# A change to a kernel

A Trainium2 kernel in raw Bass. Each change is traced through the code before it is run; then its result is given, and at the end why.

## The inputs

The reference program's inputs, by name, type and shape:

~~~text
x: float32 [4, 256, 256]
ctx_1024: float32 [4, 256, 128]
L0_xattn_in_proj_w: float32 [256, 128]
L0_xattn_conv_w: float32 [256, 1, 4]
L0_xattn_conv_b: float32 [256]
L0_xattn_x_proj_w: float32 [40, 256]
L0_xattn_dt_proj_w: float32 [256, 8]
L0_xattn_dt_proj_b: float32 [256]
L0_xattn_A_log: float32 [256, 16]
L0_xattn_D: float32 [256]
L0_ffn_router_w: float32 [64, 256]
L0_ffn_w_gate: float32 [64, 128, 256]
L0_ffn_w_up: float32 [64, 128, 256]
L0_ffn_w_down: float32 [64, 256, 128]
~~~

## The kernel

This version passes the check below. Parts that the changes do not touch are left out, as marked.

~~~python
from contextlib import ExitStack
import numpy as np
import concourse.bass as bass
from concourse import mybir
F32 = mybir.dt.float32
BF16 = mybir.dt.bfloat16
U32 = mybir.dt.uint32
ALU = mybir.AluOpType
ACT = mybir.ActivationFunctionType
AX_X = mybir.AxisListType.X
P = 128
NB, L, DM, DI = 4, 256, 128, 256
H = 256
NS, KC, R = 16, 4, 8
E, TOPK, I = 64, 8, 128
C2 = DI // P
T = NB * L
NT = T // P
# ... lines 19 to 26 stand in the diff
SLOTS = E * CAP
OVER = SLOTS + E * T
# ... lines 29 to 35 stand in the diff
    for j in range(2 * NS):
        for part in range(3):
            sel[32 * part + j, j, :] = 1
# ... lines 39 to 49 left out
def program(nc, d, out):
    with ExitStack() as ctx:
        def sb(name, shape, dt=F32):
            return ctx.enter_context(nc.sbuf_tensor(name, shape, dt))
        def sem(name):
            return ctx.enter_context(nc.semaphore(name))
        ps = ctx.enter_context(nc.psum_tensor("ps", [P, 8, 512], F32))
        ps_b = [ps[:, 2 * q:2 * q + 2, :].rearrange("p a f -> p (a f)") for q in range(2)]
        ps_c, ps_y, ps_prep, ps_post = (ps[:, k, :] for k in (4, 5, 6, 7))
        slots = nc.dram_tensor("slots", (OVER, ROW), F32, kind="Internal").ap()
        sums = [nc.dram_tensor(f"sums{q}", (T + CAP, H), F32, kind="Internal").ap() for q in range(2)]
        sel = sb("sel", [96, 2 * NS, P], BF16)
        tri = sb("tri", [P, 2, P], BF16)
        ident = sb("ident", [P, P])
        place = sb("place", [P, 2, C2 * E])
        ctx_pad = sb("ctx_pad", [P, NB, L + KC - 1])
        in_proj = sb("in_proj", [P, C2, DM])
        vecs = sb("vecs", [P, C2, KC + 3 + NS])
        xp_w = sb("xp_w", [P, C2, 104])
        dt_w = sb("dt_w", [104, DI])
# ... lines 70 to 76 stand in the diff
        x2 = sb("x2", [P, NT, H])
# ... lines 78 to 89 stand in the diff
        dt_ln = sb("dt_ln", [P, C2, L])
        dt_t = sb("dt_t", [P, C2, L])
        dt = sb("dt", [P, 2, C2, L])
        du = sb("du", [P, 2, C2, L])
        dA = sb("dA", [P, 2, HN, L])
# ... lines 95 to 115 stand in the diff
        inv_sum = sb("inv_sum", [P, C2])
        top = sb("top", [P, C2, TOPK])
        rest = sb("rest", [P, C2, E])
# ... lines 119 to 121 left out
        r_key = sb("r_key", [P, C2 * E])
        key_top = sb("key_top", [P, C2, TOPK])
        slot_of = sb("slot_of", [P, NT, TOPK], U32)
# ... lines 125 to 136 stand in the diff
        fill_made, fill_done = sem("fill_made"), sem("fill_done")
        id_made = sem("id_made")
# ... lines 139 to 154 stand in the diff
            sem(n) for n in ("yg_ready", "yT_ready", "x2_stats", "h_ready", "hT_psum", "hT_ready", "logits_ready"))
        max_ready, ex_ready, mask_ready, rank_ready, rank_used, place_ready = (
            sem(n) for n in ("max_ready", "ex_ready", "mask_ready", "rank_ready", "rank_used", "place_ready"))
        weights_ready = sem("weights_ready")
        sent = sem("sent")
        count_ready, flag_ready = sem("count_ready"), sem("flag_ready")
        w_loaded = [sem(f"w_loaded{i}") for i in range(RING)]
        xs_loaded = [sem(f"xs_loaded{i}") for i in range(RING)]
        added = [sem(f"added{i}") for i in range(RING)]
        xT_psum, xT_ready, gu_ready, sg_ready, mid_ready, y_ready, y_scaled, ws_ready = (
            sem(n) for n in ("xT_psum", "xT_ready", "gu_ready", "sg_ready", "mid_ready", "y_ready", "y_scaled", "ws_ready"))
        s_back, total_ready, s_out = [sem(f"s_back{i}") for i in range(2)], sem("total_ready"), sem("s_out")
        dn_w = [sem(f"dn_w{i}") for i in range(2)]
        dn_g, dn_s, dn_m, dn_y, dn_acc = (sem(n) for n in ("dn_g", "dn_s", "dn_m", "dn_y", "dn_acc"))
        CB, DTB, DD, AL = KC, KC + 1, KC + 2, KC + 3
        expert_w = d["w_all"]
        slot_view = slots[0:SLOTS, :].rearrange("(e p j) f -> e p j f", p=HALF, j=2)
        out_rows = out.rearrange("b l h -> (b l) h").rearrange("(t p) h -> p t h", p=P)
        x_rows = d["x"].rearrange("b l h -> (b l) h").rearrange("(t p) h -> p t h", p=P)
        def step_of(s):
            return s // SPB, (s // 2) % C2, s % 2
        block = ctx.enter_context(nc.Block())
        @block.sync
        def _(sp):
# ... lines 179 to 189 stand in the diff
            sp.wait_ge(fill_made, 2)
            for q in range(4):
                n = E // 4
                src = fill[:].rearrange("p j f -> p (j f)").unsqueeze(1).to_broadcast([HALF, n, 2 * ROW])
                sp.dma_start(slot_view[q * n:(q + 1) * n].rearrange("e p j f -> p e (j f)"),
                             src).then_inc(fill_done, 16)
            for s in range(2):
                sp.dma_start(sums[s].rearrange("(r p) h -> p r h", p=64),
                             fill[0:64, 0, 0:H].unsqueeze(1).to_broadcast([64, (T + CAP) // 64, H]),
                             ).then_inc(fill_done, 16)
            for i in range(RING):
                sp.dma_start(w_ring[:, i, :], expert_w[i]).then_inc(w_loaded[i], 16)
# ... lines 202 to 206 left out
            def load(e, i, g):
# ... lines 208 to 212 left out
                src = slot_view[bass.ds(e, 1)] if g is not None else slot_view[e:e + 1]
# ... lines 214 to 219 left out
            for i in range(RING):
                sp.wait_ge(added[i], 32 * (E // RING))
            for q in range(2):
                for s in range(2):
                    src = sums[s][q * (T // 2):(q + 1) * (T // 2), :].rearrange("(t p) h -> p t h", p=P)
                    sp.dma_start(back[q][:, s], src).then_inc(s_back[q], 16)
            for q in range(2):
                sp.wait_ge(total_ready, q + 1)
                sp.dma_start(out_rows[:, q * (NT // 2):(q + 1) * (NT // 2), :],
                             x2[:, q * (NT // 2):(q + 1) * (NT // 2), :]).then_inc(s_out, 16)
# ... lines 230 to 260 stand in the diff
                pe.wait_ge(bc_ready, b + 1)
# ... lines 262 to 270 stand in the diff
                    if b * HN + g >= 1:
# ... lines 272 to 281 stand in the diff
                pe.wait_ge(hc_dve, s + 1)
                for n in range(HN):
                    mm = pe.matmul(ps_y[:, c * L:(c + 1) * L], ident[:], hs[:, s % 2, n, :],
                                   start=(h == 0 and n == 0), stop=(h == 1 and n == HN - 1))
                mm.then_inc(y_added, 1)
            def turn_y(b):
# ... lines 288 to 293 stand in the diff
                                          yg[:, c, lc * P:(lc + 1) * P], ident[:])
                mm.then_inc(yT_ready, 1)
            def turn_h(b):
                pe.wait_ge(h_ready, b + 1)
                for lc in range(C2):
                    for c in range(C2):
                        mm = pe.transpose(ps_post[:, c * L + lc * P:c * L + (lc + 1) * P],
                                          rows[:, 2 * b + lc, c * P:(c + 1) * P], ident[:])
                mm.then_inc(hT_psum, 1)
            def router(b):
                pe.wait_ge(hT_ready, b + 1)
                for lc in range(C2):
                    for c in range(C2):
                        mm = pe.matmul(ps_post[:, lc * E:(lc + 1) * E],
                                       hT[:, c, lc * P:(lc + 1) * P], rt_w[:, c, :],
                                       start=(c == 0), stop=(c == C2 - 1))
                mm.then_inc(logits_ready, 1)
            def ranks(b):
                pe.wait_ge(mask_ready, b + 1)
                strict, ones = tri[:, 0, :], tri[:, 1, :]
                for lc in range(C2):
                    o = ps_post[:, 256 + lc * E:256 + (lc + 1) * E]
                    pe.matmul(o, strict, mask[:, lc, :], start=True, stop=False)
                    mm = pe.matmul(o, ones, seen[:], start=False, stop=(lc == 0))
                    if lc:
# ... lines 319 to 358 stand in the diff
            ranks(NB - 1)
            pe.wait_ge(place_ready, NB)
            pe.matmul(ps_post[:, 0:E], tri[:, 1, :], seen[:], start=True, stop=True).then_inc(count_ready, 1)
            def turn(e, i, g):
# ... lines 363 to 365 left out
                for j in range(2):
                    for c in range(C2):
                        mm = pe.transpose(ps[:, i % 2, c * CAP + j * HALF:c * CAP + (j + 1) * HALF],
                                          xs[:, i, j, c * P:(c + 1) * P], ident[0:HALF, 0:HALF])
                mm.then_inc(xT_psum, 1)
            def gate_up(e, i, g):
# ... lines 372 to 375 left out
                for m in range(2):
                    for c in range(C2):
                        w = w_ring[:, i, (m * C2 + c) * I:(m * C2 + c + 1) * I]
                        mm = pe.matmul(ps[:, 2 + i % 2, m * 256:m * 256 + CAP], w, xT[:, i % 2, c, :],
                                       start=(c == 0), stop=(c == C2 - 1))
                mm.then_inc(gu_ready, 1)
            def down(e, i, g):
# ... lines 383 to 385 left out
                for j in range(2):
                    mm = pe.matmul(ps[0:HALF, 4 + i % 2, j * H:(j + 1) * H],
# ... lines 388 to 404 left out
            down(E - 2, RING - 2, E // RING - 1)
            down(E - 1, RING - 1, E // RING - 1)
        @block.scalar
# ... lines 408 to 448 stand in the diff
                act.activation(dt_ln[:], dt_e[:], ACT.Ln, bias=1.0).then_inc(soft_ready, 1)
            def decay(s):
                b, c, h = step_of(s)
                act.wait_ge(dt_ready, 2 * b + 1)
                if s == 0:
                    act.wait_ge(edges, 1)
                    act.wait_ge(a_ready, 1)
                if s >= 2:
                    act.wait_ge(scan_done, s - 1)
                for n in range(HN):
# ... lines 459 to 474 stand in the diff
                act.wait_ge(done, 2 * b + 1)
                act.activation(rstd[:], rstd[:], ACT.Exp, scale=-0.5).then_inc(done, 1)
            def norm_h(b):
                act.wait_ge(x2_stats, b + 1)
                for lc in range(C2):
                    last = act.activation(rows[:, 2 * b + lc, 0:H], x2[:, 2 * b + lc, :], ACT.Identity,
                                          bias=nmr2[:, lc, :], scale=rstd2[:, lc, :])
                last.then_inc(h_ready, 1)
                act.wait_ge(hT_psum, b + 1)
                act.activation(hT[:], ps_post.rearrange("p (c l) -> p c l", c=C2),
                               ACT.Copy).then_inc(hT_ready, 1)
            def exp_router(b):
                act.wait_ge(max_ready, b + 1)
                for lc in range(C2):
                    last = act.activation(ex[:, lc, :], ps_post[:, lc * E:(lc + 1) * E], ACT.Exp,
                                          bias=neg_max[:, lc:lc + 1], accum_out=ex_sum[:, lc:lc + 1])
# ... lines 491 to 534 stand in the diff
            def silu_gate(e, i, g):
                act.wait_ge(gu_ready, e + 1)
                if not (isinstance(e, int) and e < 2):
                    act.wait_ge(mid_ready, e - 1)
                act.activation(sg[:, i % 2, :], ps[:, 2 + i % 2, 0:CAP], ACT.Silu).then_inc(sg_ready, 1)
            def scale_y(e, i, g):
                act.wait_ge(y_ready, e + 1)
                act.wait_ge(ws_ready, e + 1)
                if not (isinstance(g, int) and g == 0):
                    act.wait_ge(added[i], 32 * g)
                for j in range(2):
                    last = act.activation(y_sb[:, i, j, :], ps[0:HALF, 4 + i % 2, j * H:(j + 1) * H],
# ... lines 547 to 557 left out
                    scale_y(e - 1, (i - 1) % RING, g if i >= 1 else g - 1)
            scale_y(E - 1, RING - 1, E // RING - 1)
        @block.gpsimd
# ... lines 561 to 589 stand in the diff
                    pool.wait_ge(place_ready, b + 1)
                    pool.wait_ge(weights_ready, b + 1)
                    if b == 0:
                        pool.wait_ge(fill_done, 16 * 6)
                        pool.wait_ge(id_made, 1)
                for k in range(lo, hi):
                    t = 2 * b + k // TOPK
                    pool.indirect_dma_start(
                        slots, bass.IndirectOffsetOnAxis(slot_of[:, t, k % TOPK:k % TOPK + 1], 0),
                        rows[:, t, :], None).then_inc(sent, 16)
            soft(0)
            for s in range(STEPS):
# ... lines 602 to 612 stand in the diff
                pool.wait_ge(y_scaled, e + 1)
# ... lines 614 to 620 stand in the diff
                        y_sb[:, i, j, :], None, compute_op=ALU.add).then_inc(added[i], 16)
            for e in range(RING):
# ... lines 623 to 627 left out
        def _(dve):
            seq = [0]
            def link(ins):
# ... lines 631 to 660 stand in the diff
            def scales(mv, var, rstd, newton, nmr):
                link(dve.tensor_tensor(newton[:], rstd[:], rstd[:], ALU.mult))
                link(dve.tensor_tensor(newton[:], newton[:], var[:], ALU.mult))
# ... lines 664 to 683 stand in the diff
                for q in range(2):
                    dve.wait_ge(b_ready, 2 * s + q + 1)
                    ins = dve.tensor_tensor(
                        dBu[:, 4 * q:4 * q + 4, :], ps_b[q].rearrange("p (n l) -> p n l", n=4),
                        du[:, b % 2, c, :].unsqueeze(1).to_broadcast([P, 4, L]), ALU.mult)
                    ins.then_inc(b_used, 1)
# ... lines 690 to 693 left out
                dve.tensor_tensor_scan(
                    hs[:, s % 2].rearrange("p n l -> p (n l)"), dA[:, s % 2].rearrange("p n l -> p (n l)"),
                    dBu[:].rearrange("p n l -> p (n l)"), 0.0, ALU.mult, ALU.add).then_inc(scan_done, 1)
            def times_c(s):
# ... lines 698 to 714 stand in the diff
                link(dve.tensor_tensor(tiles, ps_post.rearrange("p (t h) -> p t h", h=H),
                                       x_sb[:, 2 * b:2 * b + 2, :], ALU.add))
                if b >= 1:
                    dve.wait_ge(h_ready, b)
                stats(tiles, st2, mv2, var2).then_inc(x2_var, 1)
            def residual_scales(b):
                dve.wait_ge(x2_root, 2 * b + 2)
                scales(mv2, var2, rstd2, newton2, nmr2).then_inc(x2_stats, 1)
            def router_max(b):
                dve.wait_ge(logits_ready, b + 1)
                if b >= 1:
                    dve.wait_ge(ex_ready, b)
                dve.tensor_reduce(neg_max[:], ps_post[:, 0:C2 * E].rearrange("p (t e) -> p t e", e=E), AX_X,
                                  ALU.max, negate=True).then_inc(max_ready, 1)
            def choose(b):
                dve.wait_ge(ex_ready, b + 1)
                for t in range(C2):
                    ins = dve.max(top[:, t, :], ex[:, t, :])
                link(ins)
                for t in range(C2):
                    ins = dve.match_replace(rest[:, t, :], top[:, t, :], ex[:, t, :], -1.0)
# ... lines 736 to 745 left out
            def places(b):
                dve.wait_ge(rank_ready, b + 1)
                rank = ps_post[:, 256:256 + C2 * E]
                dve.scalar_tensor_tensor(r_over[:], rank, float(CAP), place[:, 0, :], ALU.is_ge, ALU.mult)
                dve.scalar_tensor_tensor(r_key[:], rank, -1.0, place[:, 1, :], ALU.mult,
                                         ALU.add).then_inc(rank_used, 1)
                dve.wait_ge(rank_used, b + 1)
                link(dve.tensor_tensor(r_key[:], r_key[:], r_over[:], ALU.subtract))
                link(dve.tensor_tensor(r_key[:], r_key[:], mask[:].rearrange("p t e -> p (t e)"), ALU.mult))
                for t in range(C2):
                    ins = dve.max(key_top[:, t, :], r_key[:, t * E:(t + 1) * E])
                link(ins)
                for t in range(C2):
                    link(dve.tensor_tensor(seen[:], seen[:], mask[:, t, :], ALU.add))
                dve.tensor_scalar(slot_of[:, 2 * b:2 * b + 2, :], key_top[:], -1.0, float(KEY), ALU.mult,
                                  ALU.add).then_inc(place_ready, 1)
            dve.memset(fill[:, :, 0:ROW - 1], 0.0).then_inc(fill_made, 1)
            dve.memset(dA[:, :, :, 0:1], 0.0).then_inc(edges, 1)
            link(dve.memset(seen[:], 0.0))
            dve.wait_ge(s_small, 32)
            for c in range(C2):
                for k in range(KC):
# ... lines 768 to 804 stand in the diff
            router_max(NB - 1)
            choose(NB - 1)
            places(NB - 1)
            dve.wait_ge(count_ready, 1)
            link(dve.tensor_reduce(count[:], ps_post[:, 0:E], AX_X, ALU.max))
# ... lines 810 to 847 left out
    bc = xp[:, R:]
# ... lines 849 to 876 left out
~~~

## The check

Each version is built for the chip and then run in the instruction-level simulator with its race detector on. The run must end, and the outputs must be finite and agree with the reference within bounds. A version can fail by a data race, a semaphore race, a deadlock, NaN or inf, wrong values, a read of memory that it has not written, or a refusal by the build. The simulator fills memory that was never written with NaN and refuses most reads of bytes that still belong to an earlier tile.

## Change 1, to the kernel above

~~~diff
--- before.py
+++ after.py
@@ -19,8 +19,10 @@
 HN = NS // 2
 STEPS = NB * C2 * 2
 SPB = C2 * 2
-POOL_N = 4
 LN_EPS = 1e-5
+C_GROUPS = (0, 1, 3, 6, NS // 2)
+CONV_BANK = (4, 5, 2, 3)
+XDBL_BANK = (6, 7, 5, 6)
 CAP = 192
 HALF = CAP // 2
 ROW = H + E + 1
@@ -29,7 +31,9 @@
 KEY = 1 << 17
 SPARE = T
 WROW = 2 * C2 * I + H
-RING = 4
+RING = 8
+def pool_states(s):
+    return 6 if s < SPB + 2 else 4
 def consts():
     import ml_dtypes
     sel = np.zeros((96, 2 * NS, P), np.float32)
@@ -70,7 +74,6 @@
         rt_w = sb("rt_w", [P, C2, E])
         scaled = sb("scaled", [P, C2, KC, DM])
         conv_w = sb("conv_w", [P, C2, KC, P])
-        neg_cb = sb("neg_cb", [P, C2, 1])
         a_exp = sb("a_exp", [P, C2, NS])
         a_neg = sb("a_neg", [P, C2, NS])
         x_sb = sb("x_sb", [P, NT, H])
@@ -78,12 +81,10 @@
         rows = sb("rows", [P, NT, ROW])
         hT = sb("hT", [P, C2, L])
         fill = sb("fill", [HALF, 2, ROW])
-        v = sb("v", [P, C2, L])
-        en = sb("en", [P, C2, L])
-        u = sb("u", [P, 2, C2, L])
-        bc = sb("bc", [96, 2, L], BF16)
+        u = sb("u", [P, NB, C2, L])
+        bc = sb("bc", [96, NB, L], BF16)
         bc_rest = sb("bc_rest", [96, L])
-        dt_low = sb("dt_low", [104, L])
+        dt_low = sb("dt_low", [104, NB, L])
         dt_pos = sb("dt_pos", [P, C2, L])
         dt_abs = sb("dt_abs", [P, C2, L])
         dt_e = sb("dt_e", [P, C2, L])
@@ -95,21 +96,20 @@
         dBu = sb("dBu", [P, HN, L])
         hs = sb("hs", [P, 2, HN, L])
         c_sb = sb("c_sb", [P, 2, NS, L])
-        st = sb("st", [P, C2, 6])
-        mv = sb("mv", [P, C2, 2])
-        rstd = sb("rstd", [P, C2, 1])
-        nmr = sb("nmr", [P, C2, 1])
-        var = sb("var", [P, C2, 1])
-        newton = sb("newton", [P, C2, 1])
-        var2 = sb("var2", [P, C2, 1])
-        newton2 = sb("newton2", [P, C2, 1])
-        zn = sb("zn", [P, C2, L])
-        gz = sb("gz", [P, 2, C2, L])
+        st = sb("st", [P, NT, 6])
+        mv = sb("mv", [P, NT, 2])
+        var = sb("var", [P, NT, 1])
+        rstd = sb("rstd", [P, NT, 1])
+        newton = sb("newton", [P, NT, 1])
+        nmr = sb("nmr", [P, NT, 1])
+        gz = sb("gz", [P, NB, C2, L])
         yg = sb("yg", [P, C2, L])
         st2 = sb("st2", [P, C2, 6])
         mv2 = sb("mv2", [P, C2, 2])
         rstd2 = sb("rstd2", [P, C2, 1])
         nmr2 = sb("nmr2", [P, C2, 1])
+        var2 = sb("var2", [P, C2, 1])
+        newton2 = sb("newton2", [P, C2, 1])
         neg_max = sb("neg_max", [P, C2])
         ex = sb("ex", [P, C2, E])
         ex_sum = sb("ex_sum", [P, C2])
@@ -125,12 +125,13 @@
         count = sb("count", [P, 1])
         flag = sb("flag", [P, 1], U32)
         w_ring = sb("w_ring", [P, RING, WROW])
-        xs = sb("xs", [HALF, RING, 2, ROW])
+        xs = c_sb[0:HALF].rearrange("p a n l -> p (a n l)")[:, 0:RING * 2 * ROW].rearrange(
+            "p (i j f) -> p i j f", i=RING, j=2)
         xT = sb("xT", [P, 2, C2, CAP])
         w_slot = sb("w_slot", [HALF, RING, 2])
         sg = sb("sg", [P, 2, CAP])
         mid = sb("mid", [P, 2, CAP])
-        y_sb = sb("y_sb", [HALF, RING, 2, H])
+        y_sb = hs[0:HALF].rearrange("p a n l -> p (a n l)").rearrange("p (i j h) -> p i j h", i=RING, j=2)
         back = [dA[:, q].rearrange("p n l -> p (n l)").rearrange("p (s t h) -> p s t h", s=2, h=H)
                 for q in range(2)]
         s_ctx, s_small, s_const, s_x = (sem(n) for n in ("s_ctx", "s_small", "s_const", "s_x"))
@@ -139,16 +140,17 @@
         edges = sem("edges")
         dve_seq = sem("dve_seq")
         scaled_ready, taps_ready, conv_w_ready = sem("scaled_ready"), sem("taps_ready"), sem("conv_w_ready")
-        act_small, a_ready = sem("act_small"), sem("a_ready")
-        xc_ready, v_ready, u_ready = sem("xc_ready"), sem("v_ready"), sem("u_ready")
+        act_seq, a_ready, s_ident = sem("act_seq"), sem("a_ready"), sem("s_ident")
+        xc_ready, u_ready = sem("xc_ready"), sem("u_ready")
         xdbl_ready, low_ready, bc_ready, dtv_ready = (
             sem(n) for n in ("xdbl_ready", "low_ready", "bc_ready", "dtv_ready"))
-        act_soft, soft_ready, pool_seq, dt_ready = (
-            sem(n) for n in ("act_soft", "soft_ready", "pool_seq", "dt_ready"))
+        act_soft, soft_used, soft_ready, pool_seq, dt_ready = (
+            sem(n) for n in ("act_soft", "soft_used", "soft_ready", "pool_seq", "dt_ready"))
         dA_ready, scan_done = sem("dA_ready"), sem("scan_done")
         b_ready, b_used, c_ready, c_copied = sem("b_ready"), sem("b_used"), sem("c_ready"), sem("c_copied")
         hc_pool, hc_dve, y_added = sem("hc_pool"), sem("hc_dve"), sem("y_added")
-        z_stats, zn_ready, ez_ready, gz_ready = (sem(n) for n in ("z_stats", "zn_ready", "ez_ready", "gz_ready"))
+        z_stats, gz_ready = sem("z_stats"), sem("gz_ready")
+        e1_ready = sem("e1_ready")
         z_var, z_root, x2_var, x2_root = (
             sem(n) for n in ("z_var", "z_root", "x2_var", "x2_root"))
         yg_ready, yT_ready, x2_stats, h_ready, hT_psum, hT_ready, logits_ready = (
@@ -179,11 +181,11 @@
             for name, tile in (("in_proj", in_proj), ("vecs", vecs)):
                 sp.dma_start(tile[:], d[name]).then_inc(s_small, 16)
             sp.dma_start(ctx_pad[:], d["ctxT"]).then_inc(s_ctx, 16)
-            sp.dma_start(ident[:], d["c_ident"]).then_inc(s_const, 16)
+            sp.dma_start(ident[:], d["c_ident"]).then_inc(s_ident, 16)
+            sp.dma_start(x_sb[:], x_rows).then_inc(s_x, 16)
             sp.dma_start(xp_w[:], d["xp_w"]).then_inc(s_const, 16)
             sp.dma_start(dt_w[96:104, :], d["dt_wT"]).then_inc(s_const, 16)
             sp.dma_start(sel[:], d["c_sel"].rearrange("k (j m) -> k j m", m=P)).then_inc(s_const, 16)
-            sp.dma_start(x_sb[:], x_rows).then_inc(s_x, 16)
             sp.dma_start(rt_w[:], d["rt_w"]).then_inc(s_const, 16)
             sp.dma_start(tri[:], d["c_tri"].rearrange("p (a m) -> p a m", a=2)).then_inc(s_const, 16)
             sp.dma_start(place[:], d["c_place"].rearrange("p (a m) -> p a m", a=2)).then_inc(s_const, 16)
@@ -230,31 +232,35 @@
             sp.wait_ge(s_out, 32)
         @block.tensor
         def _(pe):
+            def bank_of(b):
+                return ps[:, CONV_BANK[b], :]
             def prep_x(b):
-                if b == 0:
-                    pe.wait_ge(conv_w_ready, 2)
-                    pe.wait_ge(s_ctx, 16)
-                if b >= 1:
-                    pe.wait_ge(soft_ready, b)
                 for c in range(C2):
                     for k in range(KC):
-                        mm = pe.matmul(ps_prep[:, c * L:(c + 1) * L], conv_w[:, c, k, :],
+                        mm = pe.matmul(bank_of(b)[:, c * L:(c + 1) * L], conv_w[:, c, k, :],
                                        ctx_pad[:, b, k:k + L], start=(k == 0), stop=(k == KC - 1))
                 mm.then_inc(xc_ready, 1)
             def prep_bc(b):
                 pe.wait_ge(u_ready, b + 1)
                 if b == 0:
-                    pe.wait_ge(s_const, 16 * 7)
+                    pe.wait_ge(s_const, 16 * 6)
+                if b == 3:
+                    pe.wait_ge(bc_ready, 1)
+                    pe.wait_ge(low_ready, 1)
+                o = ps[0:104, XDBL_BANK[b], 0:L]
                 for c in range(C2):
-                    mm = pe.matmul(ps_prep[0:104, 0:L], xp_w[:, c, :], u[:, b % 2, c, :],
-                                   start=(c == 0), stop=(c == C2 - 1))
+                    mm = pe.matmul(o, xp_w[:, c, :], u[:, b, c, :], start=(c == 0), stop=(c == C2 - 1))
                 mm.then_inc(xdbl_ready, 1)
             def prep_dt(b):
-                pe.wait_ge(low_ready, b + 1)
-                pe.wait_ge(bc_ready, b + 1)
+                if b == 0:
+                    pe.wait_ge(low_ready, 1)
+                elif b == 1:
+                    pe.wait_ge(low_ready, NB)
+                    pe.wait_ge(bc_ready, NB)
+                o = ps[:, 0, :] if b == 0 else ps_prep
                 for c in range(C2):
-                    mm = pe.matmul(ps_prep[:, c * L:(c + 1) * L], dt_w[96:96 + R, c * P:(c + 1) * P],
-                                   dt_low[96:96 + R, :], start=True, stop=True)
+                    mm = pe.matmul(o[:, c * L:(c + 1) * L], dt_w[96:96 + R, c * P:(c + 1) * P],
+                                   dt_low[96:96 + R, b, :], start=True, stop=True)
                 mm.then_inc(dtv_ready, 1)
             def spread_b(s):
                 b, c, h = step_of(s)
@@ -262,9 +268,13 @@
                 for q in range(2):
                     if s >= 1:
                         pe.wait_ge(b_used, 2 * (s - 1) + q + 1)
+                    elif q == 0:
+                        pe.wait_ge(soft_used, 1)
+                    else:
+                        pe.wait_ge(u_ready, NB)
                     for k in range(4):
                         mm = pe.matmul(ps_b[q][:, k * L:(k + 1) * L], sel[:, h * HN + 4 * q + k, :],
-                                       bc[:, b % 2, :], start=True, stop=True)
+                                       bc[:, b, :], start=True, stop=True)
                     mm.then_inc(b_ready, 1)
             def spread_c(b, n0, n1):
                 for g in range(n0, n1):
@@ -272,10 +282,13 @@
                         pe.wait_ge(c_copied, b * HN + g)
                     for k in range(2):
                         mm = pe.matmul(ps_c[:, k * L:(k + 1) * L], sel[:, NS + 2 * g + k, :],
-                                       bc[:, b % 2, :], start=True, stop=True)
+                                       bc[:, b, :], start=True, stop=True)
                     mm.then_inc(c_ready, 1)
             def add_states(s):
                 b, c, h = step_of(s)
+                if s == 0:
+                    pe.wait_ge(bc_ready, 3)
+                    pe.wait_ge(low_ready, 3)
                 if c == 0 and h == 0 and b >= 1:
                     pe.wait_ge(yg_ready, b)
                 pe.wait_ge(hc_pool, s + 1)
@@ -288,6 +301,9 @@
                 pe.wait_ge(yg_ready, b + 1)
                 if b >= 1:
                     pe.wait_ge(rank_used, b)
+                else:
+                    pe.wait_ge(low_ready, NB)
+                    pe.wait_ge(bc_ready, NB)
                 for c in range(C2):
                     for lc in range(C2):
                         mm = pe.transpose(ps_post[:, lc * H + c * P:lc * H + (c + 1) * P],
@@ -319,40 +335,46 @@
                         mm = pe.matmul(o, ones, mask[:, 0, :], start=False, stop=True)
                 mm.then_inc(rank_ready, 1)
             pe.wait_ge(scaled_ready, 2)
-            pe.wait_ge(s_const, 16 * 7)
+            pe.wait_ge(s_ident, 16)
             for c in range(C2):
                 for k in range(KC):
                     mm = pe.transpose(ps[:, 6 + c, k * P:(k + 1) * P], scaled[:, c, k, :], ident[:])
                 mm.then_inc(taps_ready, 1)
+            pe.wait_ge(conv_w_ready, 2)
+            pe.wait_ge(s_ctx, 16)
             prep_x(0)
+            prep_x(1)
             prep_bc(0)
+            prep_x(2)
+            prep_x(3)
             prep_dt(0)
+            for b in range(1, NB):
+                prep_bc(b)
             spread_b(0)
+            pe.wait_ge(u_ready, 1)
             spread_c(0, 0, HN)
             for s in range(STEPS):
                 b, c, h = step_of(s)
                 k = s % SPB
+                if s + 1 < STEPS:
+                    spread_b(s + 1)
+                if b >= 1 and k == 0:
+                    pass
                 if k == 0 and b + 1 < NB:
-                    prep_x(b + 1)
-                if s + 1 < STEPS:
-                    if k == SPB - 1:
-                        pass
-                    spread_b(s + 1)
-                if k == 1 and b + 1 < NB:
-                    prep_bc(b + 1)
+                    prep_dt(b + 1)
+                if b >= 1 and k == 1:
+                    turn_h(b - 1)
                 if b >= 1 and k == 2:
-                    turn_h(b - 1)
-                if k == 2 and b + 1 < NB:
-                    prep_dt(b + 1)
-                if b >= 1 and k == 2:
+                    ranks(b - 1)
+                if b + 1 < NB:
+                    spread_c(b + 1, C_GROUPS[k], C_GROUPS[k] + 1 if k else 0)
+                add_states(s)
+                if b + 1 < NB:
+                    spread_c(b + 1, C_GROUPS[k] + 1 if k else 0, C_GROUPS[k + 1])
+                if b >= 1 and k == 0:
+                    turn_y(b - 1)
+                if b >= 1 and k == 1:
                     router(b - 1)
-                if k >= 2 and b + 1 < NB:
-                    spread_c(b + 1, (k - 2) * HN // 2, (k - 1) * HN // 2)
-                if b >= 1 and k == 1:
-                    turn_y(b - 1)
-                if b >= 1 and k == 3:
-                    ranks(b - 1)
-                add_states(s)
             turn_y(NB - 1)
             turn_h(NB - 1)
             router(NB - 1)
@@ -408,41 +430,43 @@
         def _(act):
             def copy_c(b, n0, n1):
                 for g in range(n0, n1):
-                    if g == n0 and b >= 2:
+                    if g == 0 and b >= 2:
                         act.wait_ge(hc_pool, SPB * (b - 1))
                         act.wait_ge(hc_dve, SPB * (b - 1))
                     act.wait_ge(c_ready, b * HN + g + 1)
                     act.activation(c_sb[:, b % 2, 2 * g:2 * g + 2, :].rearrange("p n l -> p (n l)"),
                                    ps_c, ACT.Copy).then_inc(c_copied, 1)
-            def prep_v(b):
+            def silu_u(b):
                 act.wait_ge(xc_ready, b + 1)
-                if b >= 1:
-                    act.wait_ge(u_ready, b)
-                else:
-                    act.wait_ge(act_small, 1)
                 for c in range(C2):
-                    act.activation(v[:, c, :], ps_prep[:, c * L:(c + 1) * L], ACT.Identity,
-                                   bias=vecs[:, c, CB:CB + 1])
+                    last = act.activation(u[:, b, c, :], ps[:, CONV_BANK[b], c * L:(c + 1) * L], ACT.Silu,
+                                          bias=vecs[:, c, CB:CB + 1])
+                last.then_inc(u_ready, 1)
+            def silu_z(b):
+                if b == 0:
+                    act.wait_ge(z_stats, 1)
                 for c in range(C2):
-                    last = act.activation(en[:, c, :], ps_prep[:, c * L:(c + 1) * L], ACT.Exp,
-                                          bias=neg_cb[:, c, :], scale=-1.0)
-                last.then_inc(v_ready, 1)
+                    t = 2 * b + c
+                    last = act.activation(gz[:, b, c, :], x_sb[:, t, :], ACT.Silu, bias=nmr[:, t, :],
+                                          scale=rstd[:, t, :])
+                last.then_inc(gz_ready, 1)
             def prep_low(b):
                 act.wait_ge(xdbl_ready, b + 1)
-                if b >= 1:
-                    act.wait_ge(dtv_ready, b)
-                act.activation(dt_low[96:96 + R, :], ps_prep[96:96 + R, 0:L], ACT.Copy).then_inc(low_ready, 1)
+                act.activation(dt_low[96:96 + R, b, :], ps[96:96 + R, XDBL_BANK[b], 0:L],
+                               ACT.Copy).then_inc(low_ready, 1)
             def prep_soft(b):
                 act.wait_ge(dtv_ready, b + 1)
                 if b >= 1:
                     act.wait_ge(dt_ready, 2 * b)
+                src = ps[:, 0, :] if b == 0 else ps_prep
                 for c in range(C2):
-                    act.activation(dt_abs[:, c, :], ps_prep[:, c * L:(c + 1) * L], ACT.Abs,
-                                   bias=vecs[:, c, DTB:DTB + 1])
-                for c in range(C2):
-                    last = act.activation(dt_pos[:, c, :], ps_prep[:, c * L:(c + 1) * L], ACT.Relu,
+                    last = act.activation(dt_abs[:, c, :], src[:, c * L:(c + 1) * L], ACT.Abs,
                                           bias=vecs[:, c, DTB:DTB + 1])
                 last.then_inc(act_soft, 1)
+                for c in range(C2):
+                    last = act.activation(dt_pos[:, c, :], src[:, c * L:(c + 1) * L], ACT.Relu,
+                                          bias=vecs[:, c, DTB:DTB + 1])
+                last.then_inc(soft_used, 1)
                 act.wait_ge(act_soft, 2 * b + 1)
                 act.activation(dt_e[:], dt_abs[:], ACT.Exp, scale=-1.0).then_inc(act_soft, 1)
                 act.wait_ge(act_soft, 2 * b + 2)
@@ -459,16 +483,6 @@
                     last = act.activation(dA[:, s % 2, n, 1:L], dt[:, b % 2, c, 1:L], ACT.Exp,
                                           scale=a_neg[:, c, h * HN + n:h * HN + n + 1])
                 last.then_inc(dA_ready, 1)
-            def gate_z(b):
-                act.wait_ge(z_stats, b + 1)
-                if b >= 1:
-                    act.wait_ge(gz_ready, b)
-                for c in range(C2):
-                    last = act.activation(zn[:, c, :], x_sb[:, 2 * b + c, :], ACT.Identity,
-                                          bias=nmr[:, c, :], scale=rstd[:, c, :])
-                last.then_inc(zn_ready, 1)
-                act.wait_ge(zn_ready, b + 1)
-                act.activation(gz[:, b % 2], zn[:], ACT.Exp, scale=-1.0).then_inc(ez_ready, 1)
             def root(var, rstd, ready, done, b):
                 act.wait_ge(ready, b + 1)
                 act.activation(rstd[:], var[:], ACT.Ln).then_inc(done, 1)
@@ -491,44 +505,44 @@
                 last.then_inc(ex_ready, 1)
             act.preload_act_table_set("natural_log_exp_and_others")
             act.wait_ge(s_small, 32)
-            act.activation(a_exp[:], vecs[:, :, AL:AL + NS], ACT.Exp)
-            act.activation(neg_cb[:], vecs[:, :, CB:CB + 1], ACT.Copy, scale=-1.0).then_inc(act_small, 1)
-            act.wait_ge(act_small, 1)
+            act.activation(a_exp[:], vecs[:, :, AL:AL + NS], ACT.Exp).then_inc(act_seq, 1)
+            act.wait_ge(act_seq, 1)
             act.activation(a_neg[:], a_exp[:], ACT.Copy, scale=-1.0).then_inc(a_ready, 1)
-            act.wait_ge(a_ready, 1)
             for c in range(C2):
                 act.wait_ge(taps_ready, c + 1)
                 act.activation(conv_w[:, c].rearrange("p k m -> p (k m)"), ps[:, 6 + c, :],
                                ACT.Copy).then_inc(conv_w_ready, 1)
-            prep_v(0)
             root(var, rstd, z_var, z_root, 0)
+            silu_u(0)
             prep_low(0)
+            for b in range(1, NB):
+                silu_u(b)
+            for b in range(NB):
+                silu_z(b)
             prep_soft(0)
+            for b in range(1, NB):
+                prep_low(b)
             copy_c(0, 0, 2)
             decay(0)
             copy_c(0, 2, HN)
-            gate_z(0)
             for s in range(STEPS):
                 b, c, h = step_of(s)
                 k = s % SPB
+                if s + 1 < STEPS and k < 3:
+                    decay(s + 1)
+                if b + 1 < NB:
+                    copy_c(b + 1, C_GROUPS[k], C_GROUPS[k] + 1 if k else 0)
                 if k == 0 and b + 1 < NB:
-                    prep_v(b + 1)
-                if k == 1 and b + 1 < NB:
-                    root(var, rstd, z_var, z_root, b + 1)
-                    prep_low(b + 1)
-                if k == 2 and b + 1 < NB:
                     prep_soft(b + 1)
-                if s + 1 < STEPS:
+                if b >= 1 and k == 0:
+                    root(var2, rstd2, x2_var, x2_root, b - 1)
+                if b >= 1 and k == 1:
+                    norm_h(b - 1)
+                    exp_router(b - 1)
+                if b + 1 < NB:
+                    copy_c(b + 1, C_GROUPS[k] + 1 if k else 0, C_GROUPS[k + 1])
+                if s + 1 < STEPS and k == 3:
                     decay(s + 1)
-                if k >= 2 and b + 1 < NB:
-                    copy_c(b + 1, (k - 2) * HN // 2, (k - 1) * HN // 2)
-                if k == 3 and b + 1 < NB:
-                    gate_z(b + 1)
-                if b >= 1 and k == 1:
-                    root(var2, rstd2, x2_var, x2_root, b - 1)
-                    norm_h(b - 1)
-                if b >= 1 and k == 2:
-                    exp_router(b - 1)
             root(var2, rstd2, x2_var, x2_root, NB - 1)
             norm_h(NB - 1)
             exp_router(NB - 1)
@@ -561,29 +575,25 @@
         def _(pool):
             pool.iota(fill[:, :, ROW - 1].bitcast(U32), [[1, 2]], base=SPARE, channel_multiplier=2).then_inc(fill_made, 1)
             pool.iota(rows[:, :, ROW - 1].bitcast(U32), [[P, NT]], base=0, channel_multiplier=1).then_inc(id_made, 1)
-            n_seq = [0]
             def soft(b):
                 pool.wait_ge(soft_ready, b + 1)
-                pool.tensor_scalar(dt_t[:], dt_e[:], 1.0, -1.0, ALU.add, ALU.add).then_inc(pool_seq, 1)
-                pool.wait_ge(pool_seq, 4 * b + 1)
+                pool.wait_ge(e1_ready, b + 1)
                 pool.tensor_tensor(dt_t[:], dt_e[:], dt_t[:], ALU.subtract).then_inc(pool_seq, 1)
-                pool.wait_ge(pool_seq, 4 * b + 2)
+                pool.wait_ge(pool_seq, 2 * b + 1)
                 pool.tensor_tensor(dt_t[:], dt_ln[:], dt_t[:], ALU.add).then_inc(pool_seq, 1)
-                pool.wait_ge(pool_seq, 4 * b + 3)
+                pool.wait_ge(pool_seq, 2 * b + 2)
                 if b >= 2:
                     pool.wait_ge(scan_done, SPB * (b - 1))
                 pool.tensor_tensor(dt[:, b % 2], dt_pos[:], dt_t[:], ALU.add).then_inc(dt_ready, 1)
                 pool.wait_ge(dt_ready, 2 * b + 1)
-                pool.wait_ge(u_ready, b + 1)
-                pool.tensor_tensor(du[:, b % 2], dt[:, b % 2], u[:, b % 2], ALU.mult).then_inc(dt_ready, 1)
-                n_seq[0] += 1
-                pool.tensor_copy(dt_t[:, 0, 0:1], dt_e[:, 0, 0:1]).then_inc(pool_seq, 1)
+                pool.tensor_tensor(du[:, b % 2], dt[:, b % 2], u[:, b], ALU.mult).then_inc(dt_ready, 1)
             def times_c(s):
                 b, c, h = step_of(s)
                 pool.wait_ge(scan_done, s + 1)
                 pool.wait_ge(c_copied, b * HN + (h + 1) * HN // 2)
-                a = hs[:, s % 2, HN - POOL_N:HN, :]
-                pool.tensor_tensor(a, a, c_sb[:, b % 2, (h + 1) * HN - POOL_N:(h + 1) * HN, :],
+                n = pool_states(s)
+                a = hs[:, s % 2, HN - n:HN, :]
+                pool.tensor_tensor(a, a, c_sb[:, b % 2, (h + 1) * HN - n:(h + 1) * HN, :],
                                    ALU.mult).then_inc(hc_pool, 1)
             def send(b, lo, hi):
                 if lo == 0:
@@ -602,11 +612,13 @@
                 b, c, h = step_of(s)
                 k = s % SPB
                 times_c(s)
-                if k == 2 and b + 1 < NB:
+                if k == 0 and b + 1 < NB:
                     soft(b + 1)
-                if b >= 2:
-                    send(b - 2, k * 4, k * 4 + 4)
-            send(NB - 2, 0, 2 * TOPK)
+                if k == 3 and b >= 1:
+                    send(b - 1, 0, 4)
+                if k < 3 and b >= 2:
+                    send(b - 2, 4 * k + 4, 4 * k + 8)
+            send(NB - 2, 4, 2 * TOPK)
             send(NB - 1, 0, 2 * TOPK)
             pool.wait_ge(sent, 16 * NT * TOPK)
             def add_rows(e, i, g):
@@ -614,7 +626,8 @@
                 if i >= 2:
                     pool.wait_ge(added[i - 2], 32 * (g + 1))
                 elif not (isinstance(g, int) and g == 0):
-                    pool.wait_ge(added[i + 2], 32 * g)
+                    pool.wait_ge(added[i - 2 + RING], 32 * g)
+                pool.wait_ge(fill_done, 16 * 6)
                 for j in range(2):
                     pool.indirect_dma_start(
                         sums[i % 2], bass.IndirectOffsetOnAxis(xs[:, i, j, ROW - 1:ROW].bitcast(U32), 0),
@@ -631,30 +644,25 @@
                 ins.then_inc(dve_seq, 1)
                 seq[0] += 1
                 dve.wait_ge(dve_seq, seq[0])
-            def prep_u(b):
-                dve.wait_ge(v_ready, b + 1)
-                if b >= 2:
-                    dve.wait_ge(yg_ready, b - 1)
-                link(dve.tensor_scalar(en[:], en[:], 1.0, None, ALU.add))
-                link(dve.reciprocal(en[:], en[:]))
-                dve.tensor_tensor(u[:, b % 2], v[:], en[:], ALU.mult).then_inc(u_ready, 1)
+            def one_plus(b):
+                dve.wait_ge(act_soft, 2 * b + 2)
+                if b >= 1:
+                    dve.wait_ge(dt_ready, 2 * b)
+                dve.tensor_scalar(dt_t[:], dt_e[:], 1.0, -1.0, ALU.add, ALU.add).then_inc(e1_ready, 1)
             def prep_parts(b):
                 dve.wait_ge(xdbl_ready, b + 1)
-                s = bc[:, b % 2, :]
-                src = ps_prep[0:96, 0:L]
-                if b >= 2:
-                    dve.wait_ge(b_ready, 2 * SPB * (b - 1))
-                    dve.wait_ge(c_ready, HN * (b - 1))
+                s = bc[:, b, :]
+                src = ps[0:96, XDBL_BANK[b], 0:L]
                 link(dve.tensor_copy(s, src))
                 link(dve.tensor_tensor(bc_rest[:], src, s, ALU.subtract))
                 dve.tensor_copy(s[32:64], bc_rest[32:64])
                 link(dve.tensor_copy(s[64:96], bc_rest[64:96]))
                 dve.tensor_tensor(s[64:96], bc_rest[64:96], s[64:96], ALU.subtract).then_inc(bc_ready, 1)
             def stats(src, st, mv, var):
-                for c in range(C2):
+                for c in range(src.shape[1]):
                     ins = dve.bn_stats(st[:, c, :], src[:, c, :])
                 link(ins)
-                for c in range(C2):
+                for c in range(src.shape[1]):
                     ins = dve.bn_aggr(mv[:, c, :], st[:, c, :])
                 link(ins)
                 return dve.tensor_scalar(var[:], mv[:, :, 1:2], LN_EPS, None, ALU.add)
@@ -664,20 +672,6 @@
                 link(dve.tensor_scalar(newton[:], newton[:], -0.5, 1.5, ALU.mult, ALU.add))
                 link(dve.tensor_tensor(rstd[:], rstd[:], newton[:], ALU.mult))
                 return dve.scalar_tensor_tensor(nmr[:], mv[:, :, 0:1], -1.0, rstd[:], ALU.mult, ALU.mult)
-            def z_norm(b):
-                if b == 0:
-                    dve.wait_ge(s_x, 16)
-                if b >= 1:
-                    dve.wait_ge(zn_ready, b)
-                stats(x_sb[:, 2 * b:2 * b + 2, :], st, mv, var).then_inc(z_var, 1)
-            def z_scales(b):
-                dve.wait_ge(z_root, 2 * b + 2)
-                scales(mv, var, rstd, newton, nmr).then_inc(z_stats, 1)
-            def z_gate(b):
-                dve.wait_ge(ez_ready, b + 1)
-                link(dve.tensor_scalar(gz[:, b % 2], gz[:, b % 2], 1.0, None, ALU.add))
-                link(dve.reciprocal(gz[:, b % 2], gz[:, b % 2]))
-                dve.tensor_tensor(gz[:, b % 2], zn[:], gz[:, b % 2], ALU.mult).then_inc(gz_ready, 1)
             def scan_step(s):
                 b, c, h = step_of(s)
                 dve.wait_ge(dt_ready, 2 * b + 2)
@@ -698,17 +692,18 @@
                 b, c, h = step_of(s)
                 dve.wait_ge(scan_done, s + 1)
                 dve.wait_ge(c_copied, b * HN + (h + 1) * HN // 2)
-                a = hs[:, s % 2, 0:HN - POOL_N, :]
-                dve.tensor_tensor(a, a, c_sb[:, b % 2, h * HN:(h + 1) * HN - POOL_N, :],
+                n = pool_states(s)
+                a = hs[:, s % 2, 0:HN - n, :]
+                dve.tensor_tensor(a, a, c_sb[:, b % 2, h * HN:(h + 1) * HN - n, :],
                                   ALU.mult).then_inc(hc_dve, 1)
             def gated(b):
                 dve.wait_ge(y_added, SPB * (b + 1))
                 for c in range(C2):
-                    ins = dve.scalar_tensor_tensor(yg[:, c, :], u[:, b % 2, c, :], vecs[:, c, DD:DD + 1],
+                    ins = dve.scalar_tensor_tensor(yg[:, c, :], u[:, b, c, :], vecs[:, c, DD:DD + 1],
                                                    ps_y[:, c * L:(c + 1) * L], ALU.mult, ALU.add)
                 link(ins)
                 dve.wait_ge(gz_ready, b + 1)
-                dve.tensor_tensor(yg[:], yg[:], gz[:, b % 2], ALU.mult).then_inc(yg_ready, 1)
+                dve.tensor_tensor(yg[:], yg[:], gz[:, b], ALU.mult).then_inc(yg_ready, 1)
             def residual(b):
                 dve.wait_ge(yT_ready, b + 1)
                 tiles = x2[:, 2 * b:2 * b + 2, :]
@@ -768,37 +763,33 @@
                     ins = dve.tensor_scalar(scaled[:, c, k, :], in_proj[:, c, :], vecs[:, c, k:k + 1], None,
                                             ALU.mult)
                 ins.then_inc(scaled_ready, 1)
-            z_norm(0)
-            prep_u(0)
-            z_scales(0)
+            dve.wait_ge(s_x, 16)
+            stats(x_sb[:], st, mv, var).then_inc(z_var, 1)
+            dve.wait_ge(z_root, 2)
+            scales(mv, var, rstd, newton, nmr).then_inc(z_stats, 1)
             prep_parts(0)
-            z_gate(0)
+            one_plus(0)
+            for b in range(1, NB):
+                prep_parts(b)
             for s in range(STEPS):
                 b, c, h = step_of(s)
                 k = s % SPB
                 scan_step(s)
                 if b >= 1 and k == 0:
                     gated(b - 1)
-                if k == 0 and b + 1 < NB:
-                    prep_u(b + 1)
-                    z_norm(b + 1)
-                if k == 1 and b + 1 < NB:
-                    prep_parts(b + 1)
-                if b >= 1 and k == 1:
-                    residual(b - 1)
-                if b >= 1 and k == 2:
-                    router_max(b - 1)
-                if b >= 1 and k == 3:
-                    places(b - 1)
-                times_c(s)
-                if k == 1 and b + 1 < NB:
-                    z_scales(b + 1)
                 if b >= 1 and k == 1:
                     residual_scales(b - 1)
                 if b >= 1 and k == 2:
                     choose(b - 1)
-                if k == 3 and b + 1 < NB:
-                    z_gate(b + 1)
+                times_c(s)
+                if k == 0 and b + 1 < NB:
+                    one_plus(b + 1)
+                if b >= 1 and k == 0:
+                    residual(b - 1)
+                if b >= 1 and k == 1:
+                    router_max(b - 1)
+                if b >= 1 and k == 2:
+                    places(b - 1)
             gated(NB - 1)
             residual(NB - 1)
             residual_scales(NB - 1)
~~~

### Trace

1. The diff, in order.
 - Constants: `C_GROUPS=(0,1,3,6,8)`, `CONV_BANK=(4,5,2,3)`, `XDBL_BANK=(6,7,5,6)`, `RING` 4→8, `pool_states`.
 - Buffers: `u`, `bc`, `dt_low`, `gz` get NB slots; `st`/`mv`/`var`/`rstd`/`nmr` get NT; `v`, `en`, `zn`, `neg_cb` go; `xs` aliases `c_sb`, `y_sb` aliases `hs`.
 - Semaphores: `act_seq`, `s_ident`, `soft_used`, `e1_ready` are new.
 - SP: `ident` moves to `s_ident`, `x_sb` loads earlier.
 - PE: all convolutions and x projections move to a prologue; the step loop is reordered.
 - ACT: `silu_u`, `silu_z` replace the exp forms; the loop is reordered.
 - Pool: `soft` loses its first op; sends are rescheduled; `add_rows` waits on `fill_done`.
 - DVE: `one_plus` is new; LayerNorm of z is done once; the loop is reordered.

2. Do the aliases fit? `hs` holds 2·8·256 = 4096 floats per partition and `y_sb` needs 8·2·256 = 4096. `c_sb` holds 2·16·256 = 8192 and `xs` needs 8·2·321 = 5136. `w_ring` grows 12288 B; `xs` and `y_sb` release 10272 + 8192 B, and v/en/zn 6144 B; `u`, `gz`, `dt_low`, `bc` add 12288 B. Growth is about nil, so the space question closes.

3. Does a count change go astray? `s_const` is now fed by xp_w, dt_w, sel, rt_w, tri, place: six, matching `16 * 6`. `ident` is covered by `s_ident`, waited before the tap transposes. Consistent.

4. Are the prologue banks protected? Taps use banks 6 and 7; `conv_w_ready` 2 precedes `prep_x`. Convolutions go to 4, 5, 2, 3. `prep_bc(0)` writes 6 after that wait; `prep_bc(1)` writes 7; `prep_bc(2)` writes 5 after `u_ready` 3, so `silu_u(1)` has read it; `prep_bc(3)` rewrites 6 after `bc_ready` 1 and `low_ready` 1. `spread_b(0)` takes banks 0–1 after `soft_used` 1 and 2–3 after `u_ready` 4; `spread_c(0)` takes bank 4 after `u_ready` 1; `add_states(0)` takes 5 after `bc_ready` 3 and `low_ready` 3. Each reuse has its wait.

5. Can ACT `prep_low` and DVE `prep_parts` collide on one bank? They read partitions 96–103 and 0–95, different 32-partition quadrants. The Trainium skill's PSUM page says different quadrants of a bank may be accessed together. No conflict.

6. Does `prep_dt(2)` overwrite `ps_prep` under `prep_soft(1)`? At s=4 PE first runs `spread_b(5)`, which waits `b_used` 9; that DVE step waited `dt_ready` 4, which follows `soft_ready` 2, which follows the reads. Closed.

7. Soft chain: `act_soft` rises 2b+1 at dt_abs, 2b+2 at dt_e; `one_plus` waits 2b+2 and, for b≥1, `dt_ready` 2b, so the old `dt_t` has been used. `pool_seq` rises twice per batch and waits read 2b+1, 2b+2. The removed `u_ready` wait of the pool is carried by `e1_ready`, since ACT ran every `silu_u` before `prep_soft(0)`. Sound.

8. Now the step loops, PE against ACT. Is there a circular wait in batch 0? PE for k=0 sends group 0 of batch 1 after `add_states(0)`; ACT copies (0,0), none, then (0,1). For k=1 PE sends group 1, adds, sends group 2; ACT copies 1, then 2. For k=3 ACT copies 6 and 7 before `decay(4)`; PE's group 7 follows `add_states(3)`, which needs only `decay(3)`, issued at k=2. Batch 0 completes.

9. s=4 (b=1, k=0). ACT: `decay(5)`, `prep_soft(2)`, `root` waiting `x2_var` 1, then copy of group 0 of batch 2. PE: `spread_b(5)`, `prep_dt(2)`, `add_states(4)`, `spread_c(2,0,1)`, `turn_y(0)`. DVE: scan, `gated(0)`, `times_c(4)`, `one_plus(2)`, `residual(0)`. `spread_c(2, 0)` needs `c_copied` 16, already reached. `turn_y(0)` gives `yT_ready` 1, `residual` gives `x2_var` 1, ACT proceeds and copies group 0 when `c_ready` is 2·8+1 = 17. This step ends with `c_ready` = 17.

10. s=5 (b=1, k=1). On ACT, `decay(6)` passes once `scan_done` is 5. Next is `copy_c(b + 1, C_GROUPS[k], C_GROUPS[k] + 1 if k else 0)` = `copy_c(2, 1, 2)`, which does `act.wait_ge(c_ready, b * HN + g + 1)` = 16+1+1 = 18. Only after it does ACT reach `norm_h(b - 1)`, the sole source of `h_ready`.

11. What does PE do at s=5 to raise `c_ready` to 18? Its order is `spread_b(6)`, then `if b >= 1 and k == 1: turn_h(b - 1)`, and then `spread_c(2, 1, 2)`. `turn_h(0)` opens with `pe.wait_ge(h_ready, b + 1)` = 1. `h_ready` is still 0, because `norm_h(0)` has not run. So PE holds at `turn_h(0)` with `c_ready` at 17.

12. Can another path release it? `c_ready` is incremented only in PE's `spread_c`; `h_ready` only in ACT's `norm_h`. Calls on batch 2 groups before s=5 are the empty (0,0) and (0,1) at s=4, so group 1 cannot have been sent. Each engine takes its own waits in program order: TensorE's pull-ahead concerns weight loads, and its matmuls stay in order, by the Trainium skill's tensor engine page. PE waits for ACT, ACT waits for PE. DVE can finish `scan_step(5)`, `residual_scales(0)` and perhaps `times_c(5)`, none of which signals either semaphore.

13. Remaining places: `choose`, `places` and `ranks` at k=2 are ordered mask, rank, use; `add_rows` with `i - 2 + RING` gives index 6 or 7, inside eight. The loads' waits for the aliased `xs` stand in left-out lines. None of these comes before s=5.

14. Weighing: banks, counts and aliases checked hold in the printed lines. The cycle at s=5 between `turn_h(0)` and `copy_c(2, 1, 2)` occurs on every schedule, whatever the timing. The forecast is a deadlock, with PE waiting on `h_ready` ≥ 1 and ACT on `c_ready` ≥ 18.

Verdict before the run: it deadlocks (chance of passing: 3 in 100).

### Result

The version deadlocked.

~~~text
DeadlockException: Deadlock detected!
simulate(): machine quiescent with 27 timeline(s) still parked — deadlock:
  core 0 I-1339: parked on SemWait { wait: SyncWait { sync_type: semaphore, id: 130, ant_name: Some("c_ready"), wait_mode: sem_ge_imm, wait_value: Some(18), wait_reg: None }, receive_overhead_ns: 8 }
  core 0 I-1718: parked on SemWait { wait: SyncWait { sync_type: semaphore, id: 127, ant_name: Some("scan_done"), wait_mode: sem_ge_imm, wait_value: Some(7), wait_reg: None }, receive_overhead_ns: 8 }
  core 0 I-2319: parked on SemWait { wait: SyncWait { sync_type: semaphore, id: 148, ant_name: Some("logits_ready"), wait_mode: sem_ge_imm, wait_value: Some(1), wait_reg: None }, receive_overhead_ns: 7 }
[cut]
~~~

## Trying a fix

Steps 9 to 12 of the trace found this: the message's `c_ready` wait for 18 is ACT in `copy_c(2, 1, 2)`, before `norm_h(0)`, while TensorE waits in `turn_h(0)` for `h_ready` 1, before `spread_c(2, 1, 2)`. DVE lines naming `scan_done` 7 and `logits_ready` 1 belong to other waiters; the rest is cut.

~~~diff
--- before.py
+++ after.py
@@ -363,10 +363,10 @@
                 if k == 0 and b + 1 < NB:
                     prep_dt(b + 1)
-                if b >= 1 and k == 1:
-                    turn_h(b - 1)
                 if b >= 1 and k == 2:
                     ranks(b - 1)
                 if b + 1 < NB:
                     spread_c(b + 1, C_GROUPS[k], C_GROUPS[k] + 1 if k else 0)
+                if b >= 1 and k == 1:
+                    turn_h(b - 1)
                 add_states(s)
                 if b + 1 < NB:
~~~

Group 1 is now sent before `turn_h`, so ACT can copy it and reach `norm_h`. Group 2 needs only that copy, and `router` follows it before ACT waits in `exp_router`. At k=2, `ranks` needs `choose`, whose `ex_ready` was given at k=1, so no second cycle appears. Counts and space are unchanged. The risk left is a fault hidden behind the deadlock, in the send schedule or the aliased ring of eight. Chance of passing: 80 in 100.

The patched version passed the check.

The pass confirms that sending group 1 before `turn_h` ends the deadlock; the patched version was not run on a chip. The patch cures the fault and adds no wait. It gives up only `turn_h` ahead of that group. ACT's first `copy_c` could instead go between `norm_h` and `exp_router`, untested.

"DVE lines naming `scan_done` 7" is false: that wait is Pool's, in `times_c(6)`; DVE's is `logits_ready` 1. Nothing enforces the order in "`router` follows it before ACT waits in `exp_router`": ACT may already be waiting there. What counts is that neither sending group 2 nor `router` needs anything that ACT does after `norm_h(0)`.

## Why change 1 failed

The rule comes from the code: waits on one engine are met in program order, so two engines close a cycle when each waits for a signal that the other issues only after its own wait.

In the kernel before the change ACT ran `norm_h` at k=1 and `copy_c` for the next batch only at k ≥ 2, and PE ran `turn_h` ahead of `spread_c`. Both took the hand-offs in the same order. A chip would hang too, since the semaphores could never rise.

The trace in hindsight. Steps 10 to 12 decided it, and they hold. Recounted, `times_c(5)` needs `c_copied` 8+2·4 = 16, already reached, so the "perhaps" in step 12 is settled: DVE went past it to `router_max(0)`. Step 13 rested on left-out lines for the loads into the aliased `xs` and for the mask. The failing run never reached the expert loop or batch 0's mask, and the patched version's pass settles them for the simulator only.

To carry over. When a software pipeline's hand-offs are reordered on two engines, list each engine's waits and signals for every kind of step, and across step boundaries; here the cycle lies at k=1 with b ≥ 1 and b + 1 < NB. Check that no engine waits for a signal that its partner issues only after a wait on that engine's own later work.
